# A change to a kernel

A Trainium2 kernel in raw Bass. Each change is traced through the code before it is run; then its result is given, and at the end why.

## The inputs

From the reference program:

~~~python
kernel_name = 'mk_conv_preact_d1_conv_nhwc64_7823ad'
_drawn_inputs = setup_inputs
def setup_inputs(seed: int = 0):
    np.random.seed(seed)
    _w = jnp.asarray
    def _rec_inputs():
        import jax
        import jax.numpy as jnp
        _gk = jax.random.key(seed)
        x = -0.000125 + 0.9999 * jax.random.normal(jax.random.fold_in(_gk, 1), (8, 256, 256, 64), jnp.float32)
        return x
    x = _rec_inputs()
    def _L0_conv_setup():
        import jax, jax.numpy as jnp
        import numpy as np
        N, R, IN_DIM, OUT_DIM, MODE = (8, 256, 64, 64, 32)
        key = jax.random.key(seed)
        k_x, k_w0, k_w1, k_rw, k_rb = jax.random.split(key, 5)
        scale = 1.0 / (IN_DIM * OUT_DIM) * np.sqrt(IN_DIM + OUT_DIM)
        return {'x': jax.random.normal(k_x, (N, R, R, IN_DIM), dtype=jnp.float32), 'w0': jax.random.normal(k_w0, (MODE, MODE, IN_DIM, OUT_DIM, 2), dtype=jnp.float32) * scale, 'w1': jax.random.normal(k_w1, (MODE, MODE, IN_DIM, OUT_DIM, 2), dtype=jnp.float32) * scale, 'res_w': jax.random.normal(k_rw, (IN_DIM, OUT_DIM), dtype=jnp.float32) * 0.05, 'res_b': jax.random.normal(k_rb, (OUT_DIM,), dtype=jnp.float32) * 0.05}
    _L0_conv_all = _L0_conv_setup()
    _L0_conv_in = {k: v for k, v in _L0_conv_all.items() if k in ('w0', 'w1', 'res_w', 'res_b', )}
    del _L0_conv_all
    return {
        "x": x,
        "L0_conv_w0": _L0_conv_in["w0"],
        "L0_conv_w1": _L0_conv_in["w1"],
        "L0_conv_res_w": _L0_conv_in["res_w"],
        "L0_conv_res_b": _L0_conv_in["res_b"],
    }
def setup_inputs(seed=0):
    import zlib
    import numpy as np
    out = dict(_drawn_inputs(seed))
    spreads = {}
    factors = {'L0_conv_w0': 8.0, 'L0_conv_w1': 8.0}
    for name, (base, spread) in spreads.items():
        noise = np.random.default_rng([zlib.crc32(name.encode()), seed]).standard_normal(out[name].shape)
        drawn = base * np.exp(spread * noise) if base else spread * noise
        out[name] = jnp.asarray(drawn.astype(out[name].dtype))
    for name, factor in factors.items():
        out[name] = (out[name] * factor).astype(out[name].dtype)
    return out
~~~

## The kernel

This version passes the check below. Parts that the changes do not touch are left out, as marked.

~~~python
from contextlib import ExitStack
import numpy as np
import concourse.bass as bass
from concourse import mybir
N, R, C, MODE = 8, 256, 64, 32
P = 128
KW, KH = MODE, 2 * MODE
KP = KW // 2
GROUPS, EPS = 32, 1e-5
CHUNK = 16
CHUNKS = R // CHUNK
HALF = CHUNK // 2
ROW = 2 * C
CELL = CHUNK * ROW
XSLOTS = 8
BANK = 512
STATROWS = 64
MACROS = R // STATROWS
PER_MACRO = STATROWS // CHUNK
FILLS = C // 4
GK = KW // 4
AFILLS = C // 4
UNITS = R // HALF
OSLOTS = 4
ROOT_AT, SPECTRUM_AT = 7, (11, 12, 13, 15)
T_FW, T_GH, T_EH, T_EW, T_ID, T_MASK = 0, 128, 640, 1152, 1408, 1536
T_ALL = 1568
E_SCALE, H_SCALE = 2.0 ** 20, 2.0 ** 8
TINY = 2.0 ** -60
POWER_BITS = 0x7F800000
# ... lines 31 to 48 left out
    ew = np.concatenate([s * np.cos(f), -s * np.sin(f)] * 2, 0)
# ... lines 50 to 53 left out
def spectral_layer(nc, x, w0, w1, res_w, res_b, table, out):
    fp32, fp16, int32 = mybir.dt.float32, mybir.dt.float16, mybir.dt.int32
    ALU = mybir.AluOpType
    ACT = mybir.ActivationFunctionType
    AX = mybir.AxisListType
    ds = bass.ds
# ... lines 60 to 63 left out
    mixed = nc.dram_tensor("mixed_modes", [KH, P, 4 * C], fp32).ap()
    mixed_in = mixed.rearrange("k p f -> p k f")
    peaks_dram = nc.dram_tensor("peaks", [P, 1], fp32).ap()
    mixed_out = mixed.rearrange("k (g n r) f -> n r k g f", g=GK, n=N)
    with ExitStack() as ctx:
        def sb(name, shape, dtype=fp32):
            return ctx.enter_context(nc.sbuf_tensor(name, shape, dtype))
        def sem(name):
            return ctx.enter_context(nc.semaphore(name))
        ring = sb("ring", [P, XSLOTS, CELL])
        work = sb("work", [P, 2, C * P])
        spectrum = sb("spectrum", [P, KH, KP, N, 2])
        const = sb("const", [P, T_ALL])
        ones = sb("ones", [P, P])
        w_block = sb("w_block", [P, P])
        w_scaled = sb("w_scaled", [P, P])
        cells = sb("cells", [P, MACROS, GROUPS, 6])
        early = sb("early", [P, GROUPS, 6])
        spread = sb("spread", [P, MACROS, GROUPS, 2])
# ... lines 83 to 88 left out
        chan = sb("chan", [P, 4])
        scale_all = sb("scale_all", [P, N])
        shift_all = sb("shift_all", [P, N])
        dc_all = sb("dc_all", [P, N])
        ew = sb("ew", [P, 2, 2, P], fp16)
        bias = sb("bias", [1, 2 * C])
        span = sb("span", [P, 8])
        spare = sb("spare", [P, 10])
        psum = ctx.enter_context(nc.psum_tensor("psum", [P, 8, BANK], fp32))
        fw = const[:, T_FW:T_GH].rearrange("p (two m) -> p two m", two=2)
        gh = const[:, T_GH:T_EH].rearrange("p (a r m) -> p a r m", a=2, r=2)
        eh = const[:, T_EH:T_EW].rearrange("p (r h) -> p r h", r=2)
# ... lines 101 to 109 left out
        mix_out = work[:, 1, 0:4 * 2 * 4 * C].rearrange("p (m k f) -> p m k f", m=4, k=2)
        o_slot = [work[:, 0, s * CELL:(s + 1) * CELL].rearrange("p (h f) -> p h f", f=ROW) for s in range(OSLOTS)]
        flat = spectrum[:, :, :, :, :].rearrange("p a b c d -> p (a b c d)")
        rows_back = flat[:, 0:R * C // 2].bitcast(fp16).rearrange("p (h o) -> p h o", o=C)
        at = R * C // 2
        modes = flat[:, at:at + KW * C].rearrange("p (k o) -> p k o", o=C)
        at += KW * C
        xt = [flat[:, at + b * 2 * BANK:at + (b + 1) * 2 * BANK] for b in range(2)]
        at += 4 * BANK
        peaks = flat[:, at:at + P]
        correction = flat[0:1, at + P:at + P + N * C].rearrange("p (n o) -> p n o", o=C)
        S_PEAK, S_TOP, S_INV, S_POW, S_H, S_Z, S_UNZ, S_NOW = range(8)
        consts_loaded = sem("consts_loaded")
        w_cleared = sem("w_cleared")
        res_loaded = sem("res_loaded")
# ... lines 125 to 133 left out
        dve_step = sem("dve_step")
# ... lines 135 to 149 left out
        peak_ready = sem("peak_ready")
        peak_stored = sem("peak_stored")
        peaks_loaded = sem("peaks_loaded")
        scale_ready = sem("scale_ready")
        weights_ready = sem("weights_ready")
        prep_step = sem("prep_step")
        ih_done = sem("ih_done")
        hi_copied = sem("hi_copied")
        lo_copied = sem("lo_copied")
        x2_loaded = [sem(f"x2_loaded{s}") for s in range(OSLOTS)]
        xt_done = sem("xt_done")
        xt_banks = sem("xt_banks")
        z_done = sem("z_done")
        z_banks = sem("z_banks")
# ... lines 164 to 167 left out
        def _(sp):
            sp.dma_start(const[:, :], table).then_inc(consts_loaded, 16)
            def load_x(s, row, loaded):
                for part in range(2):
                    sp.dma_start(x_slot[s][:, HALF * part:HALF * (part + 1), :],
                                 x_rows[:, ds(row + HALF * part, HALF), :]).then_inc(loaded[s], 16)
            for s in range(XSLOTS):
                load_x(s, s * CHUNK, x1_loaded)
            for s in range(4):
                sp.dma_start(spare[0:1, s:s + 1], table[0:1, 0:1]).then_inc(stored[s], 16)
                sp.dma_start(spare[0:1, 4 + s:5 + s], table[0:1, 0:1]).then_inc(mixed_stored[s], 16)
            sp.wait_ge(w_cleared, 1)
            for b in range(2):
                sp.dma_start(w_block[b * C:(b + 1) * C, b * C:(b + 1) * C], res_w).then_inc(res_loaded, 16)
            sp.dma_start(bias[0:1, 0:C], res_b.rearrange("(a o) -> a o", a=1)).then_inc(res_loaded, 16)
            def refill(n, macro):
                chunks = sp.snap(CHUNKS * n + PER_MACRO * (macro + 1))
                sp.wait_ge(stats_done, chunks)
                sp.wait_ge(fw_done, chunks)
                for j in range(PER_MACRO):
                    s = (macro % 2) * PER_MACRO + j
                    load_x(s, R * n + STATROWS * (macro + 2) + CHUNK * j, x1_loaded)
            with sp.Fori(0, N - 1) as n:
                for macro in range(MACROS):
                    refill(n, macro)
            for macro in range(MACROS - 2):
                refill(N - 1, macro)
            def load_weights(s, it):
                rows = w0_rows if s < 4 else w1_rows
                for part in range(2):
                    sp.dma_start(ring[:, s, part * CELL // 2:(part + 1) * CELL // 2].rearrange(
                                     "p (a q f) -> p a q f", a=1, f=2 * C),
                                 rows[:, ds(4 * it + s % 4, 1), part * KP // 2:(part + 1) * KP // 2, :]
                                 ).then_inc(w_loaded[s], 16)
            for macro in range(2):
                sp.wait_ge(stats_done, CHUNKS * (N - 1) + PER_MACRO * (MACROS - 1 + macro))
                sp.wait_ge(fw_done, CHUNKS * (N - 1) + PER_MACRO * (MACROS - 1 + macro))
                for s in range(4 * macro, 4 * macro + 4):
                    load_weights(s, 0)
            with sp.Fori(0, 7) as it:
                for s in range(XSLOTS):
                    sp.wait_ge(mix_done, 4 + 8 * it + s + 1)
                    load_weights(s, it + 1)
            for s in range(OSLOTS):
                sp.wait_ge(mix_done, 4 + KH - 8 + s + 1)
                load_x(s, s * CHUNK, x2_loaded)
            with sp.Fori(0, N * CHUNKS // OSLOTS - 1) as four:
                for s in range(OSLOTS):
                    sp.wait_ge(added, OSLOTS * four + s + 1)
                    load_x(s, CHUNK * (OSLOTS * four + s + OSLOTS), x2_loaded)
                    sp.dma_start(out_rows[:, ds(CHUNK * (OSLOTS * four + s), CHUNK), :], o_slot[s]
                                 ).then_inc(stored[s], 16)
            last = N * CHUNKS - OSLOTS
            for s in range(OSLOTS):
                sp.wait_ge(added, last + s + 1)
                sp.dma_start(out_rows[:, CHUNK * (last + s):CHUNK * (last + s + 1), :], o_slot[s]
                             ).then_inc(stored[s], 16)
            for s in range(OSLOTS):
                sp.wait_ge(stored[s], 16 * (N * CHUNKS // OSLOTS + 1))
        @block.gpsimd
        def _(pool):
            pool.memset(w_block[:, :], 0.0).then_inc(w_cleared, 1)
            pool.memset(ones[:, :], 1.0).then_inc(ones_set, 1)
            for m in range(4):
                pool.wait_ge(mixed_stored[m], 16 * 9)
            def load_modes(n):
                for ri in range(2):
                    pool.dma_start(modes[ri * KH:(ri + 1) * KH].rearrange("p (g t) o -> p g (t o)", t=4),
                                   mixed_out[n, ri]).then_inc(modes_loaded, 16)
            load_modes(0)
            with pool.Fori(0, N - 1) as n:
                pool.wait_ge(ih_done, AFILLS * (n + 1))
                load_modes(n + 1)
        @block.scalar
        def _(act):
            act.wait_ge(consts_loaded, 16)
            nc.scalar.copy(spare[:, 8:9], const[:, 0:1]).then_inc(mix_banks, 4)
            nc.scalar.copy(spare[:, 9:10], const[:, 0:1]).then_inc(z_banks, 2)
            def copy_rows_w(n, k):
                act.wait_ge(fw_done, CHUNKS * n + k + 1)
                nc.scalar.copy(rows_w[:, :, HALF * k:HALF * (k + 1)],
                               psum[:, k % 2, :].rearrange("p (h c) -> p c h", c=C)).then_inc(rows_w_copied, 1)
            def copy_rows_h(n):
                for f in range(FILLS):
                    act.wait_ge(turned, FILLS * n + f + 1)
                    nc.scalar.copy(rows_h[:, :, 4 * f:4 * f + 4],
                                   psum[:, 2 + f % 2, :].rearrange("p (c m) -> p m c", c=4)).then_inc(rows_h_copied, 1)
            def take_root(n):
                act.wait_ge(var_ready, n + 1)
                nc.scalar.activation(root[:, :], var[:, :], ACT.Sqrt).then_inc(root_ready, 1)
            def copy_spectrum(n, b):
                act.wait_ge(fh_done, 4 * n + b + 1)
                act.wait_ge(chan_ready, n + 1)
                nc.scalar.activation(spectrum[:, :, 4 * b:4 * b + 4, ds(n, 1), :].rearrange("p k q n r -> p q (n r) k"),
                                     psum[:, 4 + b, :].rearrange("p (q r k) -> p q r k", q=4, r=2),
                                     ACT.Identity, scale=chan[:, 0:1]).then_inc(spectrum_copied, 1)
            for k in range(CHUNKS):
                copy_rows_w(0, k)
# ... lines 266 to 277 left out
            def mix_copy(it, m):
                act.wait_ge(mix_done, 4 + 8 * it + 2 * m + 2)
                act.wait_ge(mixed_stored[m], 16 * (it + 1))
                nc.scalar.copy(mix_out[:, m, :, :], psum[:, m, :].rearrange("p (k f) -> p k f", k=2)
                               ).then_inc(mix_banks, 1)
                act.wait_ge(mix_banks, 4 + 4 * it + m + 1)
                kh = 4 * it + 2 * m if m < 2 else 4 * it + MODE + 2 * (m - 2)
                act.dma_start(mixed_in[:, ds(kh, 2), :], mix_out[:, m, :, :]).then_inc(mixed_stored[m], 16)
            with act.Fori(0, 8) as it:
                for m in range(4):
                    mix_copy(it, m)
            def silu(n, it, v):
                unit = UNITS * n + 8 * it + v
                s = v // 2
                if v % 2 == 0:
                    act.wait_ge(stored[s], 16 * (4 * n + it + 1))
                act.wait_ge(z_done, unit + 1)
                bank = 2 * (v % 2)
                nc.scalar.activation(
                    o_slot[s][:, HALF * (v % 2):HALF * (v % 2 + 1), :],
                    psum[:, bank:bank + 2, :].rearrange("p b (h f) -> p (b h) f", f=ROW),
                    ACT.Silu, scale=span[:, S_NOW:S_NOW + 1]).then_inc(z_banks, 1)
            def copy_hi(n):
                for f in range(AFILLS):
                    act.wait_ge(ih_done, AFILLS * n + f + 1)
                    for half in range(2):
                        rows = slice(C * half, C * (half + 1))
                        o = 32 * half + 2 * f
                        ins = nc.scalar.activation(rows_back[rows, :, o:o + 2],
                                                   psum[rows, f % 4, :].rearrange("p (o h) -> p h o", o=2),
                                                   ACT.Identity, scale=span[rows, S_H:S_H + 1])
                    ins.then_inc(hi_copied, 1)
            def store_peak(n):
                act.wait_ge(peak_ready, n + 1)
                act.dma_start(peaks_dram, span[:, S_PEAK:S_PEAK + 1]).then_inc(peak_stored, 16)
            def load_peaks(n):
                act.wait_ge(peak_stored, 16 * (n + 1))
                act.dma_start(peaks, peaks_dram.rearrange("p a -> (p a)").partition_broadcast(P)
                              ).then_inc(peaks_loaded, 16)
            def silus(n, it, ahead=False):
                for v in range(8):
                    silu(n, it, v)
                    if ahead and v == 2:
                        store_peak(n + 1)
                    if ahead and v == 3:
                        load_peaks(n + 1)
            def begin(n):
                act.wait_ge(scale_ready, n + 1)
                copy_hi(n)
                act.wait_ge(weights_ready, n + 1)
            store_peak(0)
            load_peaks(0)
            begin(0)
            with act.Fori(0, N - 1) as n:
                with act.Fori(0, 3) as it:
                    silus(n, it)
                silus(n, 3, ahead=True)
                begin(n + 1)
            with act.Fori(0, 4) as it:
                silus(N - 1, it)
        @block.vector
        def _(dve):
            dve.wait_ge(consts_loaded, 16)
            nc.vector.tensor_copy(ew[:, 0, :, :], ew_full).then_inc(prep_step, 1)
            dve.wait_ge(prep_step, 1)
            nc.vector.tensor_tensor(ew[:, 1, :, :], ew_full, ew[:, 0, :, :], ALU.subtract).then_inc(prep_step, 1)
            steps = [0]
            STEPS = 14
            def step(n, ins):
                steps[0] += 1
                ins.then_inc(dve_step, 1)
                dve.wait_ge(dve_step, STEPS * n + steps[0])
            means = cells[:, :, :, 1:5:3]
            moments = cells[:, :, :, 2:6:3]
            def measure(n, macro, target):
                for j in range(PER_MACRO):
                    dve.wait_ge(x1_loaded[(macro % 2) * PER_MACRO + j], 32 * (2 * n + macro // 2 + 1))
                s = (macro % 2) * PER_MACRO
                rows = ring[:, s:s + PER_MACRO, :].rearrange("p s (h two c) -> p (s h) two c", two=2, c=C)
                for g in range(GROUPS):
                    ins = nc.vector.bn_stats(target[:, g, :], rows[:, :, :, 2 * g:2 * g + 2])
                ins.then_inc(stats_done, PER_MACRO)
            def sum_means(n):
                dve.wait_ge(stats_done, CHUNKS * (n + 1))
                nc.vector.tensor_reduce(sums[:, :], means.rearrange("p m g s -> p g m s"), AX.XY, ALU.add
                                        ).then_inc(sums_ready, 1)
# ... lines 364 to 377 left out
            def find_var(n):
                dve.wait_ge(totals_ready, 2 * n + 2)
                nc.vector.tensor_scalar(var[:, :], psum[:, 3, 0:GROUPS], 1.0 / (R * R * (C // GROUPS)), EPS,
                                        ALU.mult, ALU.add).then_inc(var_ready, 1)
            def find_scale_of_image(n):
                dve.wait_ge(root_ready, n + 1)
# ... lines 384 to 422 left out
            with dve.Fori(0, 8) as it:
                for s in range(8):
                    dve.wait_ge(mix_done, 8 * it + s + 1)
                    kh = 4 * it + s if s < 4 else 4 * it + MODE + s - 4
                    for half in range(2):
# ... lines 428 to 432 left out
                        ins = nc.vector.tensor_scalar(b[:, :, 1, :, 1], z[:, :, :, 0], 1.0, None, ALU.mult)
                    ins.then_inc(blocks_ready, 1)
            def xt_copy(n, it, v):
                dve.wait_ge(xt_done, UNITS * n + 8 * it + v + 1)
                nc.vector.tensor_copy(xt[v % 2].rearrange("p (b f) -> p b f", b=2),
                                      psum[:, 4 + 2 * (v % 2):6 + 2 * (v % 2), :]).then_inc(xt_banks, 1)
            def add_x(n, it, v):
                dve.wait_ge(z_banks, UNITS * n + 8 * it + v + 3)
                rows = slice(HALF * (v % 2), HALF * (v % 2 + 1))
                s = v // 2
                ins = nc.vector.tensor_tensor(o_slot[s][:, rows, :], o_slot[s][:, rows, :], x_slot[s][:, rows, :],
                                              ALU.add)
                if v % 2:
                    ins.then_inc(added, 1)
            def units(n, it, last=False, ahead=False):
                for v in range(8):
                    if not (last and v == 7):
                        xt_copy(n, it, v + 1) if v < 7 else xt_copy(n, it + 1, 0)
                    if ahead and v == 1:
                        find_peak(n + 1)
                    if ahead and v == 5:
                        find_scale(n + 1)
                    add_x(n, it, v)
            PREP = 8
            prepared = [0]
            def prep(n, ins):
                prepared[0] += 1
                ins.then_inc(prep_step, 1)
                dve.wait_ge(prep_step, 2 + PREP * n + prepared[0])
            def col(k):
                return span[:, k:k + 1]
            def find_peak(n):
                prepared[0] = 0
                prep(n, nc.vector.tensor_scalar(bias[0:1, C:2 * C].rearrange("p (a o) -> p a o", a=1),
                                                correction[:, ds(n, 1), :], 1.0, None, ALU.mult))
                dve.wait_ge(modes_loaded, 32 * (n + 1))
                prep(n, nc.vector.tensor_tensor(modes[0:1, 0, :], modes[0:1, 0, :], bias[0:1, C:2 * C], ALU.add))
                nc.vector.tensor_reduce(col(S_PEAK), modes.rearrange("p k o -> p (k o)"), AX.X, ALU.max,
                                        apply_absolute_value=True).then_inc(peak_ready, 1)
            def find_scale(n):
                dve.wait_ge(peaks_loaded, 16 * (n + 1))
                prep(n, nc.vector.tensor_reduce(col(S_TOP), peaks, AX.X, ALU.max))
                prep(n, nc.vector.tensor_scalar(col(S_TOP), col(S_TOP), TINY, None, ALU.max))
                prep(n, nc.vector.reciprocal(col(S_INV), col(S_TOP)))
                prep(n, nc.vector.tensor_scalar(col(S_POW).bitcast(int32), col(S_INV).bitcast(int32), POWER_BITS, None,
                                                ALU.bitwise_and))
                prep(n, nc.vector.tensor_scalar(col(S_Z), col(S_POW), H_SCALE * E_SCALE, None, ALU.mult))
                prep(n, nc.vector.reciprocal(col(S_UNZ), col(S_Z)))
                nc.vector.tensor_scalar(col(S_H), col(S_POW), H_SCALE, None, ALU.mult).then_inc(scale_ready, 1)
                assert prepared[0] == PREP
            def begin(n):
                xt_copy(n, 0, 0)
                nc.vector.tensor_scalar(col(S_NOW), col(S_UNZ), 1.0, None, ALU.mult)
                nc.vector.tensor_scalar(chan[:, 0:1], scale_all[:, ds(n, 1)], 1.0, None, ALU.mult
                                        ).then_inc(dve_step, 1)
                dve.wait_ge(dve_step, STEPS * N + 2 * n + 1)
                nc.vector.tensor_scalar(chan[:, 1:2], chan[:, 0:1], col(S_Z), None, ALU.mult).then_inc(dve_step, 1)
                dve.wait_ge(dve_step, STEPS * N + 2 * n + 2)
                nc.vector.tensor_scalar(w_scaled[:, :], w_block[:, :], chan[:, 1:2], None, ALU.mult
                                        ).then_inc(weights_ready, 1)
                dve.wait_ge(scale_ready, n + 1)
                for f in range(AFILLS):
                    dve.wait_ge(hi_copied, AFILLS * n + f + 1)
                    for half in range(2):
                        rows = slice(C * half, C * (half + 1))
                        other = slice(C * (1 - half), C * (2 - half))
                        o = 32 * half + 2 * f
                        ins = nc.vector.scalar_tensor_tensor(
                            rows_back[other, :, o:o + 2], psum[rows, f % 4, :].rearrange("p (o h) -> p h o", o=2),
                            span[rows, S_H:S_H + 1], rows_back[rows, :, o:o + 2], ALU.mult, ALU.subtract)
                    ins.then_inc(lo_copied, 1)
            dve.wait_ge(res_loaded, 48)
            nc.vector.tensor_scalar(bias[0:1, 0:C], bias[0:1, 0:C], float(R), None, ALU.mult).then_inc(xt_banks, 2)
            dve.wait_ge(xt_banks, 2)
            dve.wait_ge(shifts_summed, N)
            nc.vector.scalar_tensor_tensor(
                correction, psum[0:1, 4, :].rearrange("p (n o) -> p n o", o=C), -float(R),
                bias[0:1, 0:C].rearrange("p (a o) -> p a o", a=1).to_broadcast([1, N, C]), ALU.mult, ALU.add
            ).then_inc(correction_ready, 1)
            dve.wait_ge(correction_ready, 1)
            find_peak(0)
            find_scale(0)
            begin(0)
            with dve.Fori(0, N - 1) as n:
                with dve.Fori(0, 3) as it:
                    units(n, it)
                units(n, 3, last=True, ahead=True)
                begin(n + 1)
            with dve.Fori(0, 3) as it:
                units(N - 1, it)
            units(N - 1, 3, last=True)
        @block.tensor
        def _(pe):
            pe.wait_ge(consts_loaded, 16)
            pe.wait_ge(ones_set, 1)
            nc.tensor.matmul(psum[:, 0, 0:P], ones[:, :], ones[:, :], start=True, stop=True).then_inc(mix_done, 4)
            def total(n, which):
                pe.wait_ge(sums_ready, 2 * n + which + 1)
                nc.tensor.matmul(psum[:, 2 + which, 0:GROUPS], ones[:, :], sums[:, :], start=True, stop=True
                                 ).then_inc(totals_ready, 1)
            def along_w(n, k):
                if k >= 2:
                    pe.wait_ge(rows_w_copied, CHUNKS * n + k - 1)
                pe.wait_ge(x1_loaded[k % XSLOTS], 32 * (2 * n + k // XSLOTS + 1))
                for two in range(2):
                    for half in range(2):
                        ins = nc.tensor.matmul(
                            psum[half * C:(half + 1) * C, k % 2, :], fw[:, two, :],
                            x_slot[k % XSLOTS][:, HALF * half:HALF * (half + 1), two * C:(two + 1) * C],
                            start=two == 0, stop=two == 1)
                ins.then_inc(fw_done, 1)
            def turn(n):
                pe.wait_ge(rows_w_copied, CHUNKS * (n + 1))
                for f in range(FILLS):
                    if f >= 2:
                        pe.wait_ge(rows_h_copied, FILLS * n + f - 1)
                    for c in range(4):
                        ins = nc.tensor.transpose(psum[:, 2 + f % 2, c * P:(c + 1) * P], rows_w[:, 4 * f + c, :], ident)
                    ins.then_inc(turned, 1)
            def along_h(n, q):
                if q == 0:
# ... lines 554 to 561 left out
                if q % 4 == 3:
                    ins.then_inc(fh_done, 1)
                if q in (1, 2):
                    total(n, q - 1)
# ... lines 566 to 577 left out
            pe.wait_ge(spectrum_copied, 4 * N)
            pe.wait_ge(res_loaded, 48)
            for n in range(N):
                nc.tensor.matmul(psum[0:1, 4, n * C:(n + 1) * C], shift_all[:, n:n + 1], w_block[:, 0:C],
                                 start=True, stop=True).then_inc(shifts_summed, 1)
            with pe.Fori(0, 8) as it:
                for s in range(8):
# ... lines 585 to 588 left out
                    for t in range(4):
                        for v in range(2):
                            for g in range(4):
                                ins = nc.tensor.matmul(
                                    psum[32 * g:32 * (g + 1), s // 2, (4 * (s % 2) + t) * C:(4 * (s % 2) + t + 1) * C],
                                    blocks[:, s % 4, 4 * t + g, v, :, :, :].rearrange("p k n r -> p (k n r)"), w_slot[s][:, 4 * t + g, :, v],
                                    start=v == 0, stop=v == 1)
                    ins.then_inc(mix_done, 1)
            def transpose_x(n, it, v):
                s = v // 2
                if v % 2 == 0:
                    pe.wait_ge(x2_loaded[s], 32 * (4 * n + it + 1))
                pe.wait_ge(xt_banks, UNITS * n + 8 * it + v + 1)
                for row in range(HALF):
                    ins = nc.tensor.transpose(psum[:, 4 + 2 * (v % 2) + row // 4, (row % 4) * P:(row % 4 + 1) * P],
                                              x_slot[s][:, HALF * (v % 2) + row, :], ident)
                ins.then_inc(xt_done, 1)
            def sum_unit(n, it, v):
                pe.wait_ge(xt_banks, UNITS * n + 8 * it + v + 3)
                pe.wait_ge(z_banks, UNITS * n + 8 * it + v + 1)
                if v == 0:
                    pe.wait_ge(weights_ready, n + 1)
                    pe.wait_ge(hi_copied, AFILLS * (n + 1))
                    pe.wait_ge(lo_copied, AFILLS * (n + 1))
                for four in range(2):
                    row = HALF * (8 * it + v) + 4 * four
                    z = psum[:, 2 * (v % 2) + four, :].rearrange("p (h two o) -> p h two o", two=2, o=C)
                    for two in range(2):
                        for part in range(2):
                            nc.tensor.matmul(z[:, :, two, :], ew[:, part, two, :], rows_back[:, ds(row, 4), :],
                                             start=(two, part) == (0, 0), stop=False, skip_group_check=True)
                    for h in range(4):
                        c0 = (4 * four + h) * P
                        ins = nc.tensor.matmul(z[:, h, :, :], xt[v % 2][:, c0:c0 + P], w_scaled[:, :],
                                               start=False, stop=h == 3, skip_group_check=True)
                ins.then_inc(z_done, 1)
            def units(n, it, last):
                for v in range(8):
                    if not (last and v == 7):
                        transpose_x(n, it, v + 1) if v < 7 else transpose_x(n, it + 1, 0)
                    sum_unit(n, it, v)
            pe.wait_ge(mix_banks, 4 + 4 * 8)
            pe.wait_ge(correction_ready, 1)
            pe.wait_ge(prep_step, 2)
            with pe.Fori(0, N) as n:
                transpose_x(n, 0, 0)
                pe.wait_ge(peak_ready, n + 1)
                pe.wait_ge(z_banks, UNITS * n + 2)
                for f in range(AFILLS):
                    if f >= 4:
                        pe.wait_ge(hi_copied, AFILLS * n + f - 3)
                        pe.wait_ge(lo_copied, AFILLS * n + f - 3)
                    for o in range(2):
                        for half in range(2):
                            for ri in range(2):
                                tile = 2 * half + ri
                                ins = nc.tensor.matmul(psum[32 * tile:32 * (tile + 1), f % 4, o * R:(o + 1) * R],
                                                       modes[:, :, 32 * half + 2 * f + o], eh[:, ri, :],
                                                       start=True, stop=True)
                    ins.then_inc(ih_done, 1)
                with pe.Fori(0, 3) as it:
                    units(n, it, False)
                units(n, 3, True)
def kernel(x, L0_conv_w0, L0_conv_w1, L0_conv_res_w, L0_conv_res_b):
    import concourse.bacc as bacc
    from concourse.bass_utils import run_bass_kernel_spmd
    nc = bacc.Bacc("TRN2", target_bir_lowering=False, num_devices=1)
    arrays, args = {}, []
    for name, a in (("x", x), ("w0", L0_conv_w0), ("w1", L0_conv_w1), ("res_w", L0_conv_res_w),
                    ("res_b", L0_conv_res_b), ("table", constant_table())):
        a = np.ascontiguousarray(a)
        arrays[name] = a
        args.append(nc.dram_tensor(name, a.shape, mybir.dt.from_np(a.dtype), kind="ExternalInput").ap())
    out = nc.dram_tensor("out", (N, R, R, C), mybir.dt.float32, kind="ExternalOutput").ap()
    spectral_layer(nc, *args, out)
    return run_bass_kernel_spmd(nc, [arrays], core_ids=[0]).results[0]["out"]
~~~

## The check

Each version is built for the chip and then run in the instruction-level simulator with its race detector on. The run must end, and the outputs must be finite and agree with the reference within bounds. A version can fail by a data race, a semaphore race, a deadlock, NaN or inf, wrong values, a read of memory that it has not written, or a refusal by the build. The simulator fills memory that was never written with NaN and refuses most reads of bytes that still belong to an earlier tile. The race detector takes semaphore waits and drains, with what follows from them, as order. Queue order serves between TensorE's matmuls and transposes, except in the row-tile case below; on another engine it does not order a compute instruction's write after an earlier compute instruction's read, whatever the distance. It also counts as data races, when nothing orders them, two engines on one PSUM bank and 32-partition quadrant, reads included; two matmuls from different row tiles of one tiling mode into one bank and quadrant; and two Pool instructions in which different Q7 cores both read or both write the same 16 partitions, the cores being counted from each operand's start partition. A wait on an engine's compute instruction covers its earlier compute instructions. Most reads of SBUF or PSUM bytes last written under another tensor's name are refused, padding included.

## Change 1, to the kernel above

~~~diff
--- before.py
+++ after.py
@@ -22,6 +22,9 @@
 AFILLS = C // 4
 UNITS = R // HALF
 OSLOTS = 4
+AHEAD_BANK = 6
+AHEAD_AT = (0, 2, 3, 4, 6)
+FIRST_AT = 6
 ROOT_AT, SPECTRUM_AT = 7, (11, 12, 13, 15)
 T_FW, T_GH, T_EH, T_EW, T_ID, T_MASK = 0, 128, 640, 1152, 1408, 1536
 T_ALL = 1568
@@ -76,7 +79,7 @@
         const = sb("const", [P, T_ALL])
         ones = sb("ones", [P, P])
         w_block = sb("w_block", [P, P])
-        w_scaled = sb("w_scaled", [P, P])
+        w_scaled = sb("w_scaled", [P, 2, P])
         cells = sb("cells", [P, MACROS, GROUPS, 6])
         early = sb("early", [P, GROUPS, 6])
         spread = sb("spread", [P, MACROS, GROUPS, 2])
@@ -92,7 +95,7 @@
         dc_all = sb("dc_all", [P, N])
         ew = sb("ew", [P, 2, 2, P], fp16)
         bias = sb("bias", [1, 2 * C])
-        span = sb("span", [P, 8])
+        span = sb("span", [P, 12])
         spare = sb("spare", [P, 10])
         psum = ctx.enter_context(nc.psum_tensor("psum", [P, 8, BANK], fp32))
         fw = const[:, T_FW:T_GH].rearrange("p (two m) -> p two m", two=2)
@@ -110,7 +113,8 @@
         mix_out = work[:, 1, 0:4 * 2 * 4 * C].rearrange("p (m k f) -> p m k f", m=4, k=2)
         o_slot = [work[:, 0, s * CELL:(s + 1) * CELL].rearrange("p (h f) -> p h f", f=ROW) for s in range(OSLOTS)]
         flat = spectrum[:, :, :, :, :].rearrange("p a b c d -> p (a b c d)")
-        rows_back = flat[:, 0:R * C // 2].bitcast(fp16).rearrange("p (h o) -> p h o", o=C)
+        rows_back = [a.bitcast(fp16).rearrange("p (h o) -> p h o", o=C) for a in (
+            flat[:, 0:R * C // 2], ring[:, XSLOTS // 2:, :].rearrange("p s f -> p (s f)"))]
         at = R * C // 2
         modes = flat[:, at:at + KW * C].rearrange("p (k o) -> p k o", o=C)
         at += KW * C
@@ -118,7 +122,10 @@
         at += 4 * BANK
         peaks = flat[:, at:at + P]
         correction = flat[0:1, at + P:at + P + N * C].rearrange("p (n o) -> p n o", o=C)
-        S_PEAK, S_TOP, S_INV, S_POW, S_H, S_Z, S_UNZ, S_NOW = range(8)
+        at += P + N * C
+        PIECE = len(AHEAD_AT)
+        picked_modes = flat[:, at:at + 4 * PIECE * KW].rearrange("p (half o k) -> p half o k", half=2, k=KW)
+        S_PEAK, S_TOP, S_INV, S_POW, S_H, S_Z, S_CHAN, S_W, S_UNZ = range(9)
         consts_loaded = sem("consts_loaded")
         w_cleared = sem("w_cleared")
         res_loaded = sem("res_loaded")
@@ -154,6 +161,7 @@
         weights_ready = sem("weights_ready")
         prep_step = sem("prep_step")
         ih_done = sem("ih_done")
+        modes_picked = sem("modes_picked")
         hi_copied = sem("hi_copied")
         lo_copied = sem("lo_copied")
         x2_loaded = [sem(f"x2_loaded{s}") for s in range(OSLOTS)]
@@ -286,7 +294,7 @@
             with act.Fori(0, 8) as it:
                 for m in range(4):
                     mix_copy(it, m)
-            def silu(n, it, v):
+            def silu(n, cur, it, v):
                 unit = UNITS * n + 8 * it + v
                 s = v // 2
                 if v % 2 == 0:
@@ -296,17 +304,22 @@
                 nc.scalar.activation(
                     o_slot[s][:, HALF * (v % 2):HALF * (v % 2 + 1), :],
                     psum[:, bank:bank + 2, :].rearrange("p b (h f) -> p (b h) f", f=ROW),
-                    ACT.Silu, scale=span[:, S_NOW:S_NOW + 1]).then_inc(z_banks, 1)
-            def copy_hi(n):
-                for f in range(AFILLS):
-                    act.wait_ge(ih_done, AFILLS * n + f + 1)
-                    for half in range(2):
-                        rows = slice(C * half, C * (half + 1))
-                        o = 32 * half + 2 * f
-                        ins = nc.scalar.activation(rows_back[rows, :, o:o + 2],
-                                                   psum[rows, f % 4, :].rearrange("p (o h) -> p h o", o=2),
-                                                   ACT.Identity, scale=span[rows, S_H:S_H + 1])
-                    ins.then_inc(hi_copied, 1)
+                    ACT.Silu, scale=span[:, S_UNZ + cur:S_UNZ + cur + 1]).then_inc(z_banks, 1)
+            def pick_modes(n, it, f, count):
+                act.wait_ge(peak_ready, n + 1)
+                nc.scalar.copy(
+                    picked_modes[:, :, 0:2 * count, :],
+                    modes.rearrange("p k (half o) -> p half o k", half=2)[:, :, ds(2 * f, 2 * count), :]
+                ).then_inc(modes_picked, 1)
+            def copy_hi(n, cur, f, bank):
+                act.wait_ge(scale_ready, n + 1)
+                act.wait_ge(ih_done, AFILLS * n + f + 1)
+                for half in range(2):
+                    rows = slice(C * half, C * (half + 1))
+                    ins = nc.scalar.activation(rows_back[cur][rows, :, ds(32 * half + 2 * f, 2)],
+                                               psum[rows, bank, :].rearrange("p (o h) -> p h o", o=2),
+                                               ACT.Identity, scale=span[rows, S_H:S_H + 1])
+                ins.then_inc(hi_copied, 1)
             def store_peak(n):
                 act.wait_ge(peak_ready, n + 1)
                 act.dma_start(peaks_dram, span[:, S_PEAK:S_PEAK + 1]).then_inc(peak_stored, 16)
@@ -314,27 +327,43 @@
                 act.wait_ge(peak_stored, 16 * (n + 1))
                 act.dma_start(peaks, peaks_dram.rearrange("p a -> (p a)").partition_broadcast(P)
                               ).then_inc(peaks_loaded, 16)
-            def silus(n, it, ahead=False):
+            def first_round(n, cur, ahead=True):
                 for v in range(8):
-                    silu(n, it, v)
-                    if ahead and v == 2:
+                    silu(n, cur, 0, v)
+                    if ahead and v == 3:
                         store_peak(n + 1)
-                    if ahead and v == 3:
+                    if ahead and v == 4:
                         load_peaks(n + 1)
-            def begin(n):
-                act.wait_ge(scale_ready, n + 1)
-                copy_hi(n)
-                act.wait_ge(weights_ready, n + 1)
+                    if ahead and v == 5:
+                        pick_modes(n + 1, 0, 0, 1)
+                    if ahead and v == FIRST_AT:
+                        copy_hi(n + 1, 1 - cur, 0, AHEAD_BANK)
+            def round_of_units(n, cur, it, ahead=True):
+                if ahead:
+                    pick_modes(n + 1, it, PIECE * it - PIECE + 1, PIECE)
+                for v in range(8):
+                    silu(n, cur, it, v)
+                    if ahead and v in AHEAD_AT:
+                        j = AHEAD_AT.index(v)
+                        copy_hi(n + 1, 1 - cur, PIECE * it - PIECE + 1 + j, AHEAD_BANK + j % 2)
+            def image(n, cur, ahead=True):
+                first_round(n, cur, ahead)
+                with act.Fori(1, 4) as it:
+                    round_of_units(n, cur, it, ahead)
             store_peak(0)
             load_peaks(0)
-            begin(0)
-            with act.Fori(0, N - 1) as n:
-                with act.Fori(0, 3) as it:
-                    silus(n, it)
-                silus(n, 3, ahead=True)
-                begin(n + 1)
-            with act.Fori(0, 4) as it:
-                silus(N - 1, it)
+            pick_modes(0, 0, 0, 1)
+            copy_hi(0, 0, 0, AHEAD_BANK)
+            for it in range(1, 4):
+                f = PIECE * it - PIECE + 1
+                pick_modes(0, it, f, PIECE)
+                for j in range(PIECE):
+                    copy_hi(0, 0, f + j, AHEAD_BANK + j % 2)
+            with act.Fori(0, N // 2 - 1) as pair:
+                image(2 * pair, 0)
+                image(2 * pair + 1, 1)
+            image(N - 2, 0)
+            image(N - 1, 1, ahead=False)
         @block.vector
         def _(dve):
             dve.wait_ge(consts_loaded, 16)
@@ -434,8 +463,8 @@
                     ins.then_inc(blocks_ready, 1)
             def xt_copy(n, it, v):
                 dve.wait_ge(xt_done, UNITS * n + 8 * it + v + 1)
-                nc.vector.tensor_copy(xt[v % 2].rearrange("p (b f) -> p b f", b=2),
-                                      psum[:, 4 + 2 * (v % 2):6 + 2 * (v % 2), :]).then_inc(xt_banks, 1)
+                nc.vector.tensor_copy(xt[v % 2].rearrange("p (b f) -> p b f", b=2), psum[:, 4:6, :]
+                                      ).then_inc(xt_banks, 1)
             def add_x(n, it, v):
                 dve.wait_ge(z_banks, UNITS * n + 8 * it + v + 3)
                 rows = slice(HALF * (v % 2), HALF * (v % 2 + 1))
@@ -444,16 +473,7 @@
                                               ALU.add)
                 if v % 2:
                     ins.then_inc(added, 1)
-            def units(n, it, last=False, ahead=False):
-                for v in range(8):
-                    if not (last and v == 7):
-                        xt_copy(n, it, v + 1) if v < 7 else xt_copy(n, it + 1, 0)
-                    if ahead and v == 1:
-                        find_peak(n + 1)
-                    if ahead and v == 5:
-                        find_scale(n + 1)
-                    add_x(n, it, v)
-            PREP = 8
+            PREP = 10
             prepared = [0]
             def prep(n, ins):
                 prepared[0] += 1
@@ -469,7 +489,7 @@
                 prep(n, nc.vector.tensor_tensor(modes[0:1, 0, :], modes[0:1, 0, :], bias[0:1, C:2 * C], ALU.add))
                 nc.vector.tensor_reduce(col(S_PEAK), modes.rearrange("p k o -> p (k o)"), AX.X, ALU.max,
                                         apply_absolute_value=True).then_inc(peak_ready, 1)
-            def find_scale(n):
+            def find_scale(n, cur):
                 dve.wait_ge(peaks_loaded, 16 * (n + 1))
                 prep(n, nc.vector.tensor_reduce(col(S_TOP), peaks, AX.X, ALU.max))
                 prep(n, nc.vector.tensor_scalar(col(S_TOP), col(S_TOP), TINY, None, ALU.max))
@@ -477,33 +497,45 @@
                 prep(n, nc.vector.tensor_scalar(col(S_POW).bitcast(int32), col(S_INV).bitcast(int32), POWER_BITS, None,
                                                 ALU.bitwise_and))
                 prep(n, nc.vector.tensor_scalar(col(S_Z), col(S_POW), H_SCALE * E_SCALE, None, ALU.mult))
-                prep(n, nc.vector.reciprocal(col(S_UNZ), col(S_Z)))
+                prep(n, nc.vector.reciprocal(col(S_UNZ + cur), col(S_Z)))
                 nc.vector.tensor_scalar(col(S_H), col(S_POW), H_SCALE, None, ALU.mult).then_inc(scale_ready, 1)
+                prep(n, nc.vector.tensor_scalar(col(S_CHAN), scale_all[:, ds(n, 1)], 1.0, None, ALU.mult))
+                prep(n, nc.vector.tensor_scalar(col(S_W), col(S_CHAN), col(S_Z), None, ALU.mult))
+                nc.vector.tensor_scalar(w_scaled[:, cur, :], w_block[:, :], col(S_W), None, ALU.mult
+                                        ).then_inc(weights_ready, 1)
                 assert prepared[0] == PREP
-            def begin(n):
-                xt_copy(n, 0, 0)
-                nc.vector.tensor_scalar(col(S_NOW), col(S_UNZ), 1.0, None, ALU.mult)
-                nc.vector.tensor_scalar(chan[:, 0:1], scale_all[:, ds(n, 1)], 1.0, None, ALU.mult
-                                        ).then_inc(dve_step, 1)
-                dve.wait_ge(dve_step, STEPS * N + 2 * n + 1)
-                nc.vector.tensor_scalar(chan[:, 1:2], chan[:, 0:1], col(S_Z), None, ALU.mult).then_inc(dve_step, 1)
-                dve.wait_ge(dve_step, STEPS * N + 2 * n + 2)
-                nc.vector.tensor_scalar(w_scaled[:, :], w_block[:, :], chan[:, 1:2], None, ALU.mult
-                                        ).then_inc(weights_ready, 1)
-                dve.wait_ge(scale_ready, n + 1)
-                for f in range(AFILLS):
-                    dve.wait_ge(hi_copied, AFILLS * n + f + 1)
-                    for half in range(2):
-                        rows = slice(C * half, C * (half + 1))
-                        other = slice(C * (1 - half), C * (2 - half))
-                        o = 32 * half + 2 * f
-                        ins = nc.vector.scalar_tensor_tensor(
-                            rows_back[other, :, o:o + 2], psum[rows, f % 4, :].rearrange("p (o h) -> p h o", o=2),
-                            span[rows, S_H:S_H + 1], rows_back[rows, :, o:o + 2], ALU.mult, ALU.subtract)
-                    ins.then_inc(lo_copied, 1)
-            dve.wait_ge(res_loaded, 48)
-            nc.vector.tensor_scalar(bias[0:1, 0:C], bias[0:1, 0:C], float(R), None, ALU.mult).then_inc(xt_banks, 2)
-            dve.wait_ge(xt_banks, 2)
+            def copy_lo(n, cur, f, bank):
+                dve.wait_ge(hi_copied, AFILLS * n + f + 1)
+                for half in range(2):
+                    rows = slice(C * half, C * (half + 1))
+                    other = slice(C * (1 - half), C * (2 - half))
+                    ins = nc.vector.scalar_tensor_tensor(
+                        rows_back[cur][other, :, ds(32 * half + 2 * f, 2)],
+                        psum[rows, bank, :].rearrange("p (o h) -> p h o", o=2), span[rows, S_H:S_H + 1],
+                        rows_back[cur][rows, :, ds(32 * half + 2 * f, 2)], ALU.mult, ALU.subtract)
+                ins.then_inc(lo_copied, 1)
+            def first_round(n, cur, ahead=True):
+                for v in range(8):
+                    xt_copy(n, 0, v + 1) if v < 7 else xt_copy(n, 1, 0)
+                    if ahead and v == FIRST_AT + 1:
+                        copy_lo(n + 1, 1 - cur, 0, AHEAD_BANK)
+                    add_x(n, 0, v)
+                    if ahead and v == 2:
+                        find_peak(n + 1)
+                    if ahead and v == 5:
+                        find_scale(n + 1, 1 - cur)
+            def round_of_units(n, cur, it, ahead=True, last=False):
+                for v in range(8):
+                    if not (last and v == 7):
+                        xt_copy(n, it, v + 1) if v < 7 else xt_copy(n, it + 1, 0)
+                    if ahead and v - 1 in AHEAD_AT:
+                        j = AHEAD_AT.index(v - 1)
+                        copy_lo(n + 1, 1 - cur, PIECE * it - PIECE + 1 + j, AHEAD_BANK + j % 2)
+                    add_x(n, it, v)
+            def image(n, cur):
+                first_round(n, cur)
+                with dve.Fori(1, 4) as it:
+                    round_of_units(n, cur, it)
             dve.wait_ge(shifts_summed, N)
             nc.vector.scalar_tensor_tensor(
                 correction, psum[0:1, 4, :].rearrange("p (n o) -> p n o", o=C), -float(R),
@@ -511,16 +543,18 @@
             ).then_inc(correction_ready, 1)
             dve.wait_ge(correction_ready, 1)
             find_peak(0)
-            find_scale(0)
-            begin(0)
-            with dve.Fori(0, N - 1) as n:
-                with dve.Fori(0, 3) as it:
-                    units(n, it)
-                units(n, 3, last=True, ahead=True)
-                begin(n + 1)
-            with dve.Fori(0, 3) as it:
-                units(N - 1, it)
-            units(N - 1, 3, last=True)
+            find_scale(0, 0)
+            xt_copy(0, 0, 0)
+            for f in range(AFILLS):
+                copy_lo(0, 0, f, AHEAD_BANK + (f - 1) % PIECE % 2 if f else AHEAD_BANK)
+            with dve.Fori(0, N // 2 - 1) as pair:
+                image(2 * pair, 0)
+                image(2 * pair + 1, 1)
+            image(N - 2, 0)
+            first_round(N - 1, 1, ahead=False)
+            with dve.Fori(1, 3) as it:
+                round_of_units(N - 1, 1, it, ahead=False)
+            round_of_units(N - 1, 1, 3, ahead=False, last=True)
         @block.tensor
         def _(pe):
             pe.wait_ge(consts_loaded, 16)
@@ -598,12 +632,12 @@
                 s = v // 2
                 if v % 2 == 0:
                     pe.wait_ge(x2_loaded[s], 32 * (4 * n + it + 1))
-                pe.wait_ge(xt_banks, UNITS * n + 8 * it + v + 1)
+                pe.wait_ge(xt_banks, UNITS * n + 8 * it + v + 2)
                 for row in range(HALF):
-                    ins = nc.tensor.transpose(psum[:, 4 + 2 * (v % 2) + row // 4, (row % 4) * P:(row % 4 + 1) * P],
+                    ins = nc.tensor.transpose(psum[:, 4 + row // 4, (row % 4) * P:(row % 4 + 1) * P],
                                               x_slot[s][:, HALF * (v % 2) + row, :], ident)
                 ins.then_inc(xt_done, 1)
-            def sum_unit(n, it, v):
+            def sum_unit(n, cur, it, v):
                 pe.wait_ge(xt_banks, UNITS * n + 8 * it + v + 3)
                 pe.wait_ge(z_banks, UNITS * n + 8 * it + v + 1)
                 if v == 0:
@@ -615,40 +649,61 @@
                     z = psum[:, 2 * (v % 2) + four, :].rearrange("p (h two o) -> p h two o", two=2, o=C)
                     for two in range(2):
                         for part in range(2):
-                            nc.tensor.matmul(z[:, :, two, :], ew[:, part, two, :], rows_back[:, ds(row, 4), :],
+                            nc.tensor.matmul(z[:, :, two, :], ew[:, part, two, :], rows_back[cur][:, ds(row, 4), :],
                                              start=(two, part) == (0, 0), stop=False, skip_group_check=True)
                     for h in range(4):
                         c0 = (4 * four + h) * P
-                        ins = nc.tensor.matmul(z[:, h, :, :], xt[v % 2][:, c0:c0 + P], w_scaled[:, :],
+                        ins = nc.tensor.matmul(z[:, h, :, :], xt[v % 2][:, c0:c0 + P], w_scaled[:, cur, :],
                                                start=False, stop=h == 3, skip_group_check=True)
                 ins.then_inc(z_done, 1)
-            def units(n, it, last):
+            def along_h_back(n, it, f, j, free):
+                if j == 0:
+                    pe.wait_ge(modes_picked, 4 * n + it + 1)
+                if free:
+                    pe.wait_ge(lo_copied, AFILLS * n + f - (j > 0))
+                for o in range(2):
+                    for half in range(2):
+                        for ri in range(2):
+                            tile = 2 * half + ri
+                            ins = nc.tensor.matmul(psum[32 * tile:32 * (tile + 1), AHEAD_BANK + j % 2, o * R:(o + 1) * R],
+                                                   picked_modes[:, half, 2 * j + o, :], eh[:, ri, :],
+                                                   start=True, stop=True)
+                ins.then_inc(ih_done, 1)
+            def first_round(n, cur, ahead=True):
+                for v in range(8):
+                    transpose_x(n, 0, v + 1) if v < 7 else transpose_x(n, 1, 0)
+                    sum_unit(n, cur, 0, v)
+                    if ahead and v == FIRST_AT:
+                        along_h_back(n + 1, 0, 0, 0, True)
+            def round_of_units(n, cur, it, ahead=True, last=False):
                 for v in range(8):
                     if not (last and v == 7):
                         transpose_x(n, it, v + 1) if v < 7 else transpose_x(n, it + 1, 0)
-                    sum_unit(n, it, v)
+                    sum_unit(n, cur, it, v)
+                    if ahead and v in AHEAD_AT:
+                        j = AHEAD_AT.index(v)
+                        along_h_back(n + 1, it, PIECE * it - PIECE + 1 + j, j, True)
+            def image(n, cur):
+                first_round(n, cur)
+                with pe.Fori(1, 4) as it:
+                    round_of_units(n, cur, it)
             pe.wait_ge(mix_banks, 4 + 4 * 8)
             pe.wait_ge(correction_ready, 1)
             pe.wait_ge(prep_step, 2)
-            with pe.Fori(0, N) as n:
-                transpose_x(n, 0, 0)
-                pe.wait_ge(peak_ready, n + 1)
-                pe.wait_ge(z_banks, UNITS * n + 2)
-                for f in range(AFILLS):
-                    if f >= 4:
-                        pe.wait_ge(hi_copied, AFILLS * n + f - 3)
-                        pe.wait_ge(lo_copied, AFILLS * n + f - 3)
-                    for o in range(2):
-                        for half in range(2):
-                            for ri in range(2):
-                                tile = 2 * half + ri
-                                ins = nc.tensor.matmul(psum[32 * tile:32 * (tile + 1), f % 4, o * R:(o + 1) * R],
-                                                       modes[:, :, 32 * half + 2 * f + o], eh[:, ri, :],
-                                                       start=True, stop=True)
-                    ins.then_inc(ih_done, 1)
-                with pe.Fori(0, 3) as it:
-                    units(n, it, False)
-                units(n, 3, True)
+            transpose_x(0, 0, 0)
+            along_h_back(0, 0, 0, 0, False)
+            for it in range(1, 4):
+                for j in range(PIECE):
+                    f = PIECE * it - PIECE + 1 + j
+                    along_h_back(0, it, f, j, f > 1 or j == 0)
+            with pe.Fori(0, N // 2 - 1) as pair:
+                image(2 * pair, 0)
+                image(2 * pair + 1, 1)
+            image(N - 2, 0)
+            first_round(N - 1, 1, ahead=False)
+            with pe.Fori(1, 3) as it:
+                round_of_units(N - 1, 1, it, ahead=False)
+            round_of_units(N - 1, 1, 3, ahead=False, last=True)
 def kernel(x, L0_conv_w0, L0_conv_w1, L0_conv_res_w, L0_conv_res_b):
     import concourse.bacc as bacc
     from concourse.bass_utils import run_bass_kernel_spmd
~~~

### Trace

1. The diff, hunk by hunk.
- Constants: `AHEAD_BANK = 6`, `AHEAD_AT = (0, 2, 3, 4, 6)`, `FIRST_AT = 6`.
- `w_scaled` becomes `[P, 2, P]`, and `span` goes from 8 to 12 columns.
- `rows_back` becomes a list of two views, one in `spectrum` and one in `ring` slots 4 to 7.
- New view `picked_modes` in `flat`, new columns `S_CHAN`, `S_W`, `S_UNZ + cur`, new semaphore `modes_picked`.
- ScalarE: `silu` takes `cur`; new `pick_modes`; `copy_hi` handles one fill at a time; the driver becomes pairs of images.
- VectorE: `xt_copy` always reads banks 4 and 5; `PREP` becomes 10; `begin` is replaced by a longer `find_scale` and by `copy_lo`. The three lines after `begin` go too: `dve.wait_ge(res_loaded, 48)`, the scaling of `bias` with `.then_inc(xt_banks, 2)`, and `dve.wait_ge(xt_banks, 2)`.
- TensorE: `transpose_x` always writes banks 4 and 5 and waits for `... + v + 2`; `sum_unit` takes `cur`; `along_h_back` replaces the inline loop, using banks 6 and 7; the driver becomes pairs.

2. Views. `flat` holds 64·16·8·2 = 16384 fp32 elements. `rows_back[0]` takes 0 to 8191, `modes` 8192 to 10239, `xt` 10240 to 12287, `peaks` 12288 to 12415, and `correction` 12416 to 12927. `picked_modes` takes 4·5·32 = 640 more and ends at 13568. `rows_back[1]` uses 4·2048 = 8192 fp32 of `ring`, which viewed as fp16 is 256·64. Both views fit.

3. SBUF space, in bytes per partition. `ring`, `work` and `spectrum` are 65536 each, 196608 together. The other printed tensors: `const` 6272, `ones` 512, `w_block` 512, `w_scaled` 1024, `cells` 3072, `early` 768, `spread` 1024, `chan` 16, three of 32, `ew` 1024, `bias` 512, `span` 48, `spare` 40. The sum is 211528. The usable space of the Trainium skill's "SBUF — State Buffer" page is about 208 KiB, leaving about 1,300 for the tensors declared in lines 83 to 88, which are left out. The growth is 512 + 16 = 528. The full total cannot be formed, so a refusal for space is possible but not shown.

4. `PREP`. `find_peak` calls `prep` twice. `find_scale` calls it for `S_TOP` twice, `S_INV`, `S_POW`, `S_Z`, `S_UNZ + cur`, `S_CHAN` and `S_W`, eight times. 2 + 8 = 10 meets `assert prepared[0] == PREP`. For n = 0 the waits on `prep_step` run from 3 to 12, after the two increments from building `ew`. The count agrees.

5. The `xt_banks` protocol before the change. The removed line gave a starting credit of 2. `transpose_x(0, 0, 0)` waited for 1 and unit 1 for 2, both met by the credit, and `sum_unit(0, 0, 0)` waited for 3, which is the credit plus one `xt_copy`. These thresholds only make sense if that line is the sole source of credit and each `xt_copy` adds 1; an additional source in unseen code would let unit 0's `sum_unit` run before its copy.

6. The protocol after the change. `transpose_x` now has `pe.wait_ge(xt_banks, UNITS * n + 8 * it + v + 2)`. For unit 0 it needs 2, and for unit 1 it needs 3, the copy of unit 0 having freed banks 4 and 5. `sum_unit` still needs 3 for unit 0. A starting credit of 2 would fit this exactly. Is it still given somewhere? In the VectorE hunk, `.then_inc(xt_banks, 2)` is a removed line, and the added lines between it and `dve.wait_ge(shifts_summed, N)` are only `copy_lo`, `first_round`, `round_of_units` and `image`. The only printed increment left is the `.then_inc(xt_banks, 1)` in `xt_copy`. Lines the diff does not touch are the same in both versions, so nothing was moved there.

7. First trip with real values, `xt_banks` = 0.
- TensorE passes `mix_banks` 36, `correction_ready` 1 and `prep_step` 2, then meets `transpose_x(0, 0, 0)`: `x2_loaded[0]` ≥ 32 is met by the load, and `xt_banks` ≥ 2 is not.
- VectorE runs `correction`, `find_peak(0)`, `find_scale(0, 0)`, then `xt_copy(0, 0, 0)`, whose `dve.wait_ge(xt_done, UNITS * n + 8 * it + v + 1)` needs `xt_done` ≥ 1. That comes only from the `ins.then_inc(xt_done, 1)` of the transpose.
- Thus TensorE waits for VectorE's copies, and VectorE waits for TensorE's transpose. Even the first copy would bring only 1, below the 2 required.
- ScalarE passes `store_peak(0)`, `load_peaks(0)` and `pick_modes(0, 0, 0, 1)`, then stops in `copy_hi` at `ih_done` ≥ 1, which `along_h_back` behind the stuck transpose would give. SP waits on `added`, and Pool on `ih_done` ≥ 16. No engine can break the cycle.

8. The other two removed lines. Without `bias` scaled by `float(R)`, `correction` adds `bias` unscaled, a finite error in the DC row that would show later if the run went on. Is the read of `bias` still ordered after its DMA? VectorE waits `shifts_summed` ≥ N, and TensorE issued those matmuls after `pe.wait_ge(res_loaded, 48)`, so the order follows through the two waits.

9. Could a race be reported before the stall? The new accesses that run are `pick_modes(0, 0, 0, 1)` and the end of `find_scale(0, 0)`. `pick_modes` reads `modes` after `peak_ready`, which follows VectorE's last write of `modes`. Its destination in `flat` was last used by the mixing stage, and `modes_loaded` waits behind `mixed_stored`, so `peak_ready` orders that too. The `w_scaled[:, 0, :]` write has no earlier reader, and `S_CHAN` and `S_W` are each followed by a `prep` wait. `correction` reads bank 4 while TensorE is held at `correction_ready`. Nothing unordered was found.

10. Later places, not reached. `silu` for image n reads `S_UNZ + cur` while `find_scale` writes the other column. `rows_back[1]` shares `ring` slots 4 to 7, and `x2_loaded` uses slots 0 to 3 only. The `along_h_back` banks 6 and 7 are separate from banks 4 and 5. These do not change the ranking.

11. Weighing. The circular wait between `transpose_x(0, 0, 0)` and `xt_copy(0, 0, 0)` holds on every schedule and comes before any output. The unscaled `bias` would be wrong values, but lies behind the stall. The space refusal is only a possibility. The forecast is that the build succeeds and the run stops in deadlock.

Verdict before the run: it deadlocks (chance of passing: 2 in 100).

### Result

The version deadlocked.

~~~text
DeadlockException: Deadlock detected!
simulate(): machine quiescent with 55 timeline(s) still parked — deadlock:
  core 0 I-2531: parked on SemWait { wait: SyncWait { sync_type: semaphore, id: 159, ant_name: Some("xt_done"), wait_mode: sem_ge_imm, wait_value: Some(1), wait_reg: None }, receive_overhead_ns: 7 }
  core 0 I-4740: parked on SemWait { wait: SyncWait { sync_type: semaphore, id: 160, ant_name: Some("xt_banks"), wait_mode: sem_ge_imm, wait_value: Some(2), wait_reg: None }, receive_overhead_ns: 29 }
[cut]
~~~

## Trying a fix

Steps 5 to 7 found it: I-4740, parked on `xt_banks` at 2, is the held transpose, and I-2531, parked on `xt_done` at 1, the copy behind it. Restoring the three removed lines supplies the credit of 2 and also cures the unscaled `bias` of step 8. The message is cut after these two.

~~~diff
--- before.py
+++ after.py
@@ -537,4 +537,7 @@
                 with dve.Fori(1, 4) as it:
                     round_of_units(n, cur, it)
+            dve.wait_ge(res_loaded, 48)
+            nc.vector.tensor_scalar(bias[0:1, 0:C], bias[0:1, 0:C], float(R), None, ALU.mult).then_inc(xt_banks, 2)
+            dve.wait_ge(xt_banks, 2)
             dve.wait_ge(shifts_summed, N)
             nc.vector.scalar_tensor_tensor(
~~~

With credit 2, unit u's transpose waits for u + 2, which is the copy of unit u - 1, and its `sum_unit` waits for u + 3, its own copy. The `bias` write ends before `correction` reads it. The patch adds no memory. The risk lies in the first run of the pair driver: a race on banks 6 and 7, `picked_modes` or `rows_back[1]`. Recounting their waits found none, so a pass is likely. Chance of passing: 89 in 100.

The patched version passed the check.

The pass confirms that the restored credit cures the circular wait and that the patched version's outputs agree with the reference; nothing was run on a chip. The `res_loaded` wait keeps the scaling of `bias` after its DMA, and the wait on `xt_banks` puts `correction` after the scaling. No run tested either wait, or the scaling, apart from the credit. The two image buffers and all other parts of the change remain.

## Why change 1 failed

The rule is the code's own semaphore arithmetic: where each of two engines waits for the other's increments, one of them must be able to pass its first such wait with increments that do not lie behind the other's first such wait, here with a starting credit given ahead of the cycle. Before the change, the scaling of `bias` gave that credit ahead of VectorE's first `xt_copy`, so the first transpose could pass. The Trainium skill's "Debugging Trainium Hangs" page lists an unsatisfiable set of semaphore waits as a cause of hangs, so a chip would hang too (not run).

The trace in hindsight. The forecast before the first run was right, and steps 6 and 7 decided it. Step 8 miscounts its lines: the scaling of `bias` is on the same line as the lost `.then_inc(xt_banks, 2)`, not one of "the other two". Recounted: the printed tensors sum to 211528 bytes, the views end at 13568 elements, and `prep` is called ten times. The result settles the doubt of step 3, since the version built and ran. The second fault, the unscaled `bias` of step 8, had already entered `correction`, which VectorE computes before `xt_copy(0, 0, 0)`; what lies behind the stall, where step 11 puts the fault, is its effect on the outputs, which were never compared in that run. The patched version does not have it. Step 3 rests on left-out lines and said so; step 5 allowed for unseen code, and step 9 places the last use of the `picked_modes` bytes in a mixing stage whose code is partly left out, without saying so.

To carry over. When a change removes a helper and the setup lines next to it, list every increment in the removed lines and recount each semaphore's starting credit against the first wait on it, above all where two engines wait on each other's counts.
